# A change to a kernel

A Trainium2 kernel in raw Bass. Each change is traced through the code before it is run; then its result is given, and at the end why.

## The inputs

The reference program's inputs, by name, type and shape:

~~~text
L0_attn_x: float32 [4, 2048, 512]
L0_attn_W_kv_down: float32 [512, 128]
L0_attn_W_k_up: float32 [128, 512]
L0_attn_W_v_up: float32 [128, 512]
L0_attn_W_q: float32 [512, 512]
L0_attn_W_q_rope: float32 [512, 32]
L0_attn_W_k_rope: float32 [128, 32]
L0_attn_W_o: float32 [512, 512]
L0_ffn_W_r: float32 [512, 512]
L0_ffn_W_k: float32 [512, 512]
L0_ffn_W_v: float32 [512, 512]
L0_ffn_mu_r: float32 [512]
L0_ffn_mu_k: float32 [512]
L0_c: float32 [4, 512]
L0_wmod: float32 [512, 3072]
~~~

## The kernel

This version passes the check below. Parts that the changes do not touch are left out, as marked.

~~~python
from contextlib import ExitStack
import concourse.bass as bass
from concourse import mybir
F32 = mybir.dt.float32
F32R = mybir.dt.float32r
BF16 = mybir.dt.bfloat16
ALU = mybir.AluOpType
ACT = mybir.ActivationFunctionType
AX_X = mybir.AxisListType.X
P = 128
NB, T, D = 4, 2048, 512
NH, HD, DR = 16, 32, 32
DC = 128
CH = 512
NCH = NB * T // CH
TCH = T // CH
NC = D // P
TB = CH // P
GH = P // HD
NG = NH // GH
NU = NG * NB
SCALE = (HD + DR) ** -0.5
EPS = 1e-5
MASKED = -1e30
def as_f32(ap):
    return ap.bitcast(F32)
def waits(eng, *pairs):
    pairs = [(sem, v if isinstance(v, int) else eng.snap(v)) for sem, v in pairs]
    for sem, v in pairs:
        eng.wait_ge(sem, v)
def wait_alone(eng, sem, value, mark):
    eng.wait_ge(sem, value)
    eng.sem_inc(mark, 1)
def three_pass(mm, out, stat, mov, first=True, last=True):
    mm(out, stat[0], mov[0], start=first, stop=False)
    mm(out, stat[1], mov[0], start=False, stop=False)
    return mm(out, stat[0], mov[1], start=False, stop=last)
def setup(nc, keep, dram, scratch, prj):
    with ExitStack() as ctx:
        sb = lambda n, s, d: ctx.enter_context(nc.sbuf_tensor("mod_" + n, s, d))
        sem = lambda n: ctx.enter_context(nc.semaphore("mod_" + n))
# ... lines 42 to 45 left out
        rows = sb("rows", [NB, 4, D], F32)
        graw, gabs, gate = (sb(n, [NB, 2, D], F32) for n in ("graw", "gabs", "gate"))
        ps_col = ctx.enter_context(nc.psum_tensor("mod_ps_col", [P, 4, NC, NB], F32))
        ps_row = ctx.enter_context(nc.psum_tensor("mod_ps_row", [NB, 6, D], F32))
        c_in, w_in = sem("c_in"), [sem(f"w_in{part}") for part in range(6)]
        e_done, v_chain, s_ready = sem("e_done"), sem("v_chain"), sem("s_ready")
        col_ready, row_ready, gate_ready, gate_stored = sem("col_ready"), sem("row_ready"), sem("gate_ready"), sem("gate_stored")
        fill, filled, rows_ready = sem("fill"), sem("filled"), sem("rows_ready")
        w_hi, w_lo = sem("w_hi"), sem("w_lo")
        block = ctx.enter_context(nc.Block())
        @block.sync
        def _(sp):
            for c in range(NC):
                sp.dma_start(c_t[:, c, :], dram["c"][:, c * P:(c + 1) * P].rearrange("b p -> p b"), allow_slow_non_contiguous=True).then_inc(c_in, 16)
            for part in COLUMN_PARTS + GATE_PARTS:
                cols = slice(part * D, (part + 1) * D)
                sp.dma_start(wmod[:, :, cols], dram["wmod"].rearrange("(c p) n -> p c n", p=P)[:, :, cols]).then_inc(w_in[part], 16)
# ... lines 63 to 67 left out
        def _(act):
# ... lines 69 to 73 left out
        @block.gpsimd
        def _(pool):
            pool.memset(keep["ident_f"][:], 0.0).then_inc(fill, 1)
            pool.memset(keep["ident_b"][:], 0.0).then_inc(fill, 1)
            pool.memset(keep["mask_kq"][:], 0.0).then_inc(fill, 1)
            pool.memset(keep["mask_qk"][:], 0.0).then_inc(fill, 1)
            pool.wait_ge(fill, 4)
            for name in ("ident_f", "ident_b"):
                pool.affine_select(out=keep[name][:], in_=keep[name][:], compare_op=ALU.not_equal, fill=1.0,
                                   base=0, pattern=[[-1, P]], channel_multiplier=1).then_inc(filled, 1)
# ... lines 84 to 90 stand in the diff
            def link(ins):
                links[0] += 1
                ins.then_inc(v_chain, 1)
                dve.wait_ge(v_chain, links[0])
            dve.memset(keep["minus_half"][:], -0.5)
            dve.memset(keep["ones32"][:], 1.0)
            link(dve.memset(keep["carry_flag"][:], 1.0))
            for n in range(0, NCH, TCH):
                dve.memset(keep["carry_flag"][:, n:n + 1], 0.0)
            dve.wait_ge(e_done, 1)
            link(dve.tensor_scalar(e_t[:], e_t[:], 1.0, None, ALU.add))
            link(dve.reciprocal(e_t[:], e_t[:]))
            dve.tensor_tensor(s_t[:], c_t[:], e_t[:], ALU.mult).then_inc(s_ready, 1)
            for i, part in enumerate(COLUMN_PARTS):
                dve.wait_ge(row_ready, i + 1)
                dve.tensor_copy(rows[:, i, :], ps_row[:, part, :]).then_inc(rows_ready, 1)
            dve.wait_ge(col_ready, 4)
            for i, plus in enumerate((0.0, 1.0, 0.0, 1.0)):
                for b in range(NB):
                    dve.tensor_scalar(keep["mod"][:, i, :, b * TCH:(b + 1) * TCH],
                                      ps_col[:, i, :, b:b + 1].broadcast_to([P, NC, TCH]), plus, None, ALU.add)
# ... lines 112 to 116 left out
            link(dve.tensor_scalar(graw[:], graw[:], -1.0, None, ALU.add))
            dve.scalar_tensor_tensor(out=gate[:], in0=gabs[:], scalar=0.25, in1=graw[:],
                                     op0=ALU.max, op1=ALU.mult).then_inc(gate_ready, 1)
            for i, (raw, (hi, lo)) in enumerate(prj["weights"]):
                dve.wait_ge(w_hi, i + 1)
                dve.tensor_tensor(lo[:], raw[:], as_f32(hi[:]), ALU.subtract).then_inc(w_lo, 1)
        @block.tensor
        def _(pe):
            pe.wait_ge(s_ready, 1)
            for part in COLUMN_PARTS + GATE_PARTS:
                pe.wait_ge(w_in[part], 16)
                for c in range(NC):
                    mm = pe.matmul(ps_row[:, part, :], s_t[:, c, :], wmod[:, c, part * D:(part + 1) * D],
                                   start=(c == 0), stop=(c == NC - 1))
                mm.then_inc(row_ready, 1)
            pe.wait_ge(filled, 4)
            for i in range(4):
                pe.wait_ge(rows_ready, i + 1)
                for c in range(NC):
                    mm = pe.transpose(ps_col[:, i, c, :], rows[:, i, c * P:(c + 1) * P], keep["ident_f"][0:NB, 0:NB])
                mm.then_inc(col_ready, 1)
# ... lines 138 to 140 left out
def load_projection(sp, dram, prj):
    w_in, x_v = prj["w_in"], dram["x"].rearrange("b (t m p) d -> (b t) p m d", m=TB, p=P)
    sp.dma_start(prj["x_sb"][:], x_v[0]).then_inc(prj["x_in"], 16)
    (draw, _), (qrraw, _), (wraw, _), (krraw, _), (upraw, _) = prj["weights"]
    sp.dma_start(draw[:], dram["w_down"].rearrange("(c p) n -> p c n", p=P)).then_inc(w_in, 16)
    qr = dram["w_qr"].rearrange("(c p) n -> p c n", p=P)
    sp.dma_start(qrraw[:, :, 0:DR], qr).then_inc(w_in, 16)
    sp.dma_start(qrraw[:, :, DR:DR + DR // 2], qr[:, :, DR // 2:]).then_inc(w_in, 16)
    sp.dma_start(qrraw[:, :, DR + DR // 2:], qr[:, :, 0:DR // 2]).then_inc(w_in, 16)
    sp.dma_start(wraw[:], dram["w_q"].rearrange("(c p) n -> p c n", p=P)).then_inc(w_in, 16)
    sp.dma_start(krraw[:, 0:DR], dram["w_kr"]).then_inc(w_in, 16)
    sp.dma_start(krraw[:, DR:DR + DR // 2], dram["w_kr"][:, DR // 2:]).then_inc(w_in, 16)
    sp.dma_start(krraw[:, DR + DR // 2:], dram["w_kr"][:, 0:DR // 2]).then_inc(w_in, 16)
# ... lines 154 to 156 left out
def projection_buffers(nc, ctx):
    sb = lambda n, s, d: ctx.enter_context(nc.sbuf_tensor("prj_" + n, s, d))
    pair = lambda n, s: (sb(n + "_hi", s, F32R), sb(n + "_lo", s, F32R))
    weights = [(sb(n + "_raw", s, F32), pair(n, s)) for n, s in (
        ("w_down", [P, NC, DC]), ("w_qr", [P, NC, 2 * DR]), ("w_q", [P, NC, D]), ("w_kr", [P, 2 * DR]), ("w_up", [P, 2, D]))]
    prj = {"weights": weights, "x_sb": sb("x_sb", [P, TB, D], F32),
           "rot_tab": sb("rot_tab", [2 * DR, CH], F32)}
    for n in ("w_in", "x_in", "tab_in"):
        prj[n] = ctx.enter_context(nc.semaphore("prj_" + n))
    return prj
def projection(nc, keep, dram, scratch, prj):
    with ExitStack() as ctx:
        sb = lambda n, s, d: ctx.enter_context(nc.sbuf_tensor("prj_" + n, s, d))
        sem = lambda n: ctx.enter_context(nc.semaphore("prj_" + n))
# ... lines 171 to 183 left out
        rot_a, rot_b = sb("rot_a", [DR, 2, CH], F32), sb("rot_b", [DR, 2, CH], F32)
        rot_f = sb("rot_f", [DR, 2, CH], F32)
        rot = pair("rot", [DR, 2, CH])
        ps_t = ctx.enter_context(nc.psum_tensor("prj_ps_t", [P, NC, CH], F32))
        ps = ctx.enter_context(nc.psum_tensor("prj_ps_proj", [P, 4, CH], F32))
# ... lines 189 to 197 left out
        IDX = {g: i for i, g in enumerate(GRP)}
        USES = [len(range(s, NGRP, 4)) for s in range(4)]
        HI = {g: i + 1 for i, g in enumerate(g for g in GRP if g not in ("qr", "kr") and g[0] != "v")}
# ... lines 201 to 208 left out
        sp_mark, dve_mark = sem("sp_mark"), sem("dve_mark")
        block = ctx.enter_context(nc.Block())
        @block.sync
        def _(sp):
# ... lines 213 to 219 left out
            def body(n, load_x, load_tab):
                if load_x:
                    wait_alone(sp, xn_ready, TB * (n + 1) + TB, sp_mark)
                    sp.dma_start(x_sb[:], x_v[n + 2]).then_inc(x_in, 16)
                wait_alone(sp, hi_ready, len(HI) * n + HI["q3"], sp_mark)
                sp.dma_start(to["q_hi"][n], as_f32(q[0][:])).then_inc(st_q, 16)
                wait_alone(sp, *was_taken("q3", n), sp_mark)
                wait_alone(sp, *was_taken("q2", n), sp_mark)
                wait_alone(sp, *was_taken("q1", n), sp_mark)
                wait_alone(sp, *was_taken("q0", n), sp_mark)
                sp.dma_start(to["q_lo"][n], as_f32(q[1][:])).then_inc(st_q, 16)
                wait_alone(sp, rot_hi, 2 * n + 2, sp_mark)
                if load_tab:
                    sp.dma_start(rot_tab[:], dram["rope"][n + 1]).then_inc(tab_in, 16)
                for j in range(2):
                    sp.dma_start(to_r[0][j][n], as_f32(rot[0][:, j, None, :]).broadcast_to([DR, NG, CH])).then_inc(st_r, 16)
                wait_alone(sp, rot_lo, 2 * n + 2, sp_mark)
                for j in range(2):
                    sp.dma_start(to_r[1][j][n], as_f32(rot[1][:, j, None, :]).broadcast_to([DR, NG, CH])).then_inc(st_r, 16)
                wait_alone(sp, hi_ready, len(HI) * n + HI["k3"], sp_mark)
                sp.dma_start(to["k_hi"][n], as_f32(k[0][:])).then_inc(st_k, 16)
                for g in ("k3", "k2", "k1", "k0"):
                    wait_alone(sp, *was_taken(g, n), sp_mark)
                sp.dma_start(to["k_lo"][n], as_f32(k[1][:])).then_inc(st_k, 16)
                for g in ("v0", "v1", "v2", "v3"):
                    wait_alone(sp, *was_taken(g, n), sp_mark)
# ... lines 246 to 253 left out
        def _(dve):
            for t in taken:
                dve.sem_inc(t, 1)
            def layernorm(n):
# ... lines 258 to 260 left out
                wait_alone(dve, bn_done, TB * n + TB, dve_mark)
# ... lines 262 to 264 left out
                dve.tensor_scalar(veps[:], mv[:, :, 1], EPS, None, ALU.add).then_inc(veps_done, 1)
# ... lines 266 to 272 left out
            def modulate(n, reuse):
                for c in range(NC):
# ... lines 275 to 277 left out
                    dve.tensor_scalar(h_f[:, c, :], ps_t[:, c, :], keep["mod"][:, 1, c, bass.ds(n, 1)],
                                      keep["mod"][:, 0, c, bass.ds(n, 1)], ALU.mult, ALU.add).then_inc(hf_ready, 1)
            def rotate(g, j, n, reuse):
# ... lines 281 to 284 left out
                dve.tensor_tensor(rot_a[:, j, :], ps[0:DR, b, :], rot_tab[0:DR, :], ALU.mult).then_inc(rot_mul, 1)
                dve.tensor_tensor(rot_b[:, j, :], ps[DR:2 * DR, b, :], rot_tab[DR:2 * DR, :], ALU.mult).then_inc(taken[b], 1)
# ... lines 287 to 290 left out
                dve.tensor_tensor(rot_f[:, j, :], rot_a[:, j, :], rot_b[:, j, :], ALU.add).then_inc(rot_sum, 1)
            def low_part(g, dst, hi, n, store, per):
# ... lines 293 to 296 left out
                dve.tensor_tensor(dst, ps[:, b, :], as_f32(hi), ALU.subtract).then_inc(taken[b], 1)
# ... lines 298 to 325 left out
        def _(act):
# ... lines 327 to 333 left out
            def high_part(g, dst, n, store, per):
# ... lines 335 to 337 left out
                act.copy(dst, ps[:, IDX[g] % 4, :]).then_inc(hi_ready, 1)
# ... lines 339 to 347 left out
            def body(n, nxt):
# ... lines 349 to 360 left out
                for c in range(NC):
                    if nxt:
# ... lines 363 to 372 left out
        def _(pool):
            def inv_std(n):
                pool.wait_ge(veps_done, n + 1)
                pool.tensor_tensor(rstd[:], veps[:], keep["minus_half"][:], ALU.pow).then_inc(rstd_done, 1)
            def low_h(n):
                for c in range(NC):
                    pool.wait_ge(hhi_ready, NC * n + c + 1)
                    pool.tensor_tensor(h[1][:, c, :], h_f[:, c, :], as_f32(h[0][:, c, :]), ALU.subtract).then_inc(hlo_ready, 1)
            def low_rotary(j, n):
                pool.wait_ge(rot_hi, 2 * n + j + 1)
                pool.tensor_tensor(rot[1][:, j, :], rot_f[:, j, :], as_f32(rot[0][:, j, :]), ALU.subtract).then_inc(rot_lo, 1)
            def body(n, nxt):
                if nxt:
# ... lines 386 to 388 left out
                if nxt:
# ... lines 390 to 396 left out
        def _(pe):
            mm = pe.matmul
            def transposes(n, reuse):
# ... lines 400 to 402 left out
                for c in range(NC):
                    for m in range(TB):
                        last = pe.transpose(ps_t[:, c, m * P:(m + 1) * P], xn[:, m, c * P:(c + 1) * P], keep["ident_f"][:])
                    last.then_inc(t_ready, 1)
            def over_channels(g, w, lo_col, width, n):
                pe.wait_ge(*bank_free(g, n))
                for c in range(NC):
                    if IDX[g] == 0:
                        pe.wait_ge(hlo_ready, NC * n + c + 1)
                    last = three_pass(mm, ps[0:width, IDX[g] % 4, :],
                                      [a[:, c, lo_col:lo_col + width] for a in w], [a[:, c, :] for a in h],
                                      first=(c == 0), last=(c == NC - 1))
                last.then_inc(grp_ready, 1)
            def from_latent(g, stat, mov, width, n):
                pe.wait_ge(*bank_free(g, n))
                three_pass(mm, ps[0:width, IDX[g] % 4, :], stat, mov).then_inc(grp_ready, 1)
            def body(n, nxt):
# ... lines 420 to 422 left out
                over_channels("qr", w_qr, 0, 2 * DR, n)
                product_q(0)
                pe.wait_ge(*was_taken("c", n))
                from_latent("kr", [a[:] for a in w_kr], [a[:] for a in ckv], 2 * DR, n)
# ... lines 427 to 430 left out
                if nxt:
                    transposes(n + 1, True)
                product_q(3)
                product_k(2)
                product_k(3)
                for m in range(TB):
                    from_latent(f"v{m}", [a[:, m * P:(m + 1) * P] for a in ckv], [a[:, 1, :] for a in w_up], P, n)
            transposes(0, False)
            with pe.Fori(0, NCH - 1) as n:
                body(n, True)
            body(NCH - 1, False)
STEPS = [TB * (j + 1) for j in range(TCH)]
# ... lines 443 to 450 stand in the diff
    return CH - max(0, s - FIRST[j] - TB * j) * P
def sum_shares():
    out = []
    for j, owners in enumerate(SHARE_OF):
        mine = [i for i, o in enumerate(owners) if o == "G"]
        if mine:
# ... lines 457 to 463 stand in the diff
    if s == NSTEP:
        return CH // 2
    return step_width(s) * (2 if any(s - FIRST[j] in (2, 3) for j in range(1, TCH)) else 5) // 5
def max_schedule():
    plan = {s: [] for s in range(NSTEP + 1)}
    pieces = [max_pieces(j) for j in range(TCH)]
    own = [it for it in pieces[2] if not for_next(it)] + pieces[3]
    ahead = pieces[0] + [it for it in pieces[2] if for_next(it)] + pieces[1]
    for items, steps in ((own, range(1, 22)), (ahead, range(23, NSTEP + 1))):
        seen, done = 0, 0
        for s in steps:
            seen += room(s)
            upto = len(items) * seen // sum(map(room, steps))
            plan[s] += items[done:upto]
            done = upto
    for j in range(TCH):
        last = max(s for s in plan if pieces[j][-1] in plan[s])
        plan[min(last + 1, NSTEP)].append((j, "turn"))
    return plan
def attention(nc, keep, scratch):
    with ExitStack() as ctx:
        sb = lambda n, s, d: ctx.enter_context(nc.sbuf_tensor("att_" + n, s, d))
        sem = lambda n: ctx.enter_context(nc.semaphore("att_" + n))
        k_a = sb("k_a", [P, GH, T], F32R)
        k_b = sb("k_b", [2 * HD + 1, GH, T], F32R)
        q_a = [sb(f"q_a{j}", [P, GH, CH], F32R) for j in range(TCH)]
        q_b = [sb(f"q_b{j}", [2 * HD + 1, GH, CH], F32R) for j in range(TCH)]
        v = sb("v", [P, TCH, TB, P], F32)
        probs = [sb(f"probs{i}", [P, GH, CH], F32) for i in range(RING)]
        k_next = sb("k_next", [P, GH, CH], F32R)
        sum_g = sb("sum_g", [P, GH, CH], F32)
        piece_max = sb("piece_max", [P, TCH, GH * TB, TCH], F32)
        row_max = sb("row_max", [P, TCH, GH * TB], F32)
        neg_max = sb("neg_max", [GH * TB, TCH, P], F32R)
        o_raw, rden, o_sb = (sb(n, [P, CH], F32) for n in ("o_raw", "rden", "o_sb"))
# ... lines 499 to 505 stand in the diff
        m_in = [sem(f"m_in{j}") for j in range(TCH)]
        scores_ready = sem("scores_ready")
        probs_ready = sem("probs_ready")
        pv_done = sem("pv_done")
        sum_added = sem("sum_added")
        o_copied = sem("o_copied")
        den_ready = sem("den_ready")
        rden_ready = sem("rden_ready")
        kn_in = sem("kn_in")
        o_ready = sem("o_ready")
        o_stored = sem("o_stored")
        piece_ready, piece_taken = sem("piece_ready"), sem("piece_taken")
# ... lines 518 to 520 left out
        ORDER = [item for s in range(NSTEP + 1) for item in PLAN[s]]
        AHEAD = (max_pieces(0) + [(0, "turn")] + max_pieces(1) + [it for it in max_pieces(2) if for_next(it)]
                 + [(1, "turn")])
        NPIECE = len(ORDER)
        assert NSTEP % RING == 0
        NAHEAD = len(AHEAD)
        SHARES = sum_shares()
        def heads_ready(u, s, hh):
            return GH * (NSTEP * u + s) + hh + 1 + SBANKS
        def summed(u, j, i):
            return len(SHARES) * (u + 1) + next(n for n, (jj, steps) in enumerate(SHARES) if jj == j and i in steps) + 1
        CLOSED = [j for j in range(TCH) if set(SHARE_OF[j]) != {"T"}]
        def denominators_ready(u, j):
            if j not in CLOSED:
                return pv_done, NSTEP * u + FIRST[j] + STEPS[j] + RING
            return den_ready, len(CLOSED) * u + CLOSED.index(j) + 2
        DEN_AT = {min(FIRST[j] + STEPS[j] + 1, NSTEP): j for j in range(TCH)}
        STEP_OF = [(j, i) for j in range(TCH) for i in range(STEPS[j])]
        def kept_items(s, nxt):
            return [it for it in PLAN[s] if nxt or not for_next(it)]
        def turned(u, j):
# ... lines 542 to 548 stand in the diff
            heads = {a: scratch[a].rearrange("n (h r) t -> n r h t", h=GH) for a in ("q_hi", "q_lo", "k_hi", "k_lo")}
            def rotary(a, i):
                return scratch[a][i][:, None, :].broadcast_to([DR, GH, CH])
            def load_q(u, j):
                i = TCH * u + j
                for row, src in ((0, heads["q_hi"][i]), (HD, rotary("qr_hi", i)),
                                 (2 * HD, heads["q_hi"][i]), (3 * HD, rotary("qr_hi", i))):
# ... lines 556 to 573 stand in the diff
                wait_alone(sp, piece_taken, turned(u, j), sp_mark)
                sp.dma_start(as_f32(q_b[j][2 * HD:2 * HD + 1, :, :]).rearrange("o h (r t) -> o (h r) t", t=P),
                             as_f32(neg_max[:, j, :])).then_inc(m_in[j], 16)
            def store_o(u, j):
                wait_alone(sp, o_ready, TCH * u + j + 2, sp_mark)
                sp.dma_start(scratch["o"][TCH * u + j], o_sb[:]).then_inc(o_stored, 16)
            def body(u, nxt):
                if nxt:
                    load_k_next(u + 1)
                for j in range(TCH - 1):
                    if j >= 1:
                        place_max(u, j + 1)
                    if nxt:
                        wait_alone(sp, scores_ready, GH * (NSTEP * u + FIRST[j] + STEPS[j]), sp_mark)
                        load_q(u + 1, j)
                    store_o(u, j)
                if nxt:
                    for j in range(TCH):
                        wait_alone(sp, scores_ready, GH * (NSTEP * u + FIRST[TCH - 1] + TB * (j + 1)), sp_mark)
                        load_k(u + 1, j)
                        wait_alone(sp, pv_done, NSTEP * u + FIRST[TCH - 1] + TB * (j + 1) + RING, sp_mark)
# ... lines 595 to 599 left out
                if nxt:
# ... lines 601 to 613 left out
        def _(act):
            act.sem_inc(probs_ready, SBANKS)
            act.sem_inc(o_copied, 1)
            def exponentials(u, j, i):
                s = FIRST[j] + i
                c0 = max(0, i - TB * j) * P
                old = (s - RING) % NSTEP
                for hh in range(GH):
                    act.wait_ge(scores_ready, GH * (NSTEP * u + s) + hh + 1)
                    if hh == 0:
                        need = [(pv_done, NSTEP * u + s + 1)]
                        if SHARE_OF[STEP_OF[old][0]][STEP_OF[old][1]] != "T":
                            need.append((sum_added, summed(u if s >= RING else u - 1, *STEP_OF[old])))
                        waits(act, *need)
                    act.activation(probs[s % RING][:, hh, c0:CH], ps_s[(GH * s + hh) % SBANKS][:, c0:CH], ACT.Exp,
                                   scale=SCALE).then_inc(probs_ready, 1)
            def take_output(u, j):
                act.wait_ge(pv_done, NSTEP * u + FIRST[j] + STEPS[j] + RING)
# ... lines 632 to 636 left out
                        exponentials(u, j, i)
                        if i == 0 and j:
                            take_output(u, j - 1)
                take_output(u, TCH - 1)
            with act.Fori(0, NU) as u:
                body(u)
        @block.vector
        def _(dve):
            dve.sem_inc(o_ready, 1)
            dve.sem_inc(o_stored, 1)
# ... lines 647 to 662 stand in the diff
            def invert(u, j, r):
                if r == 0:
                    waits(dve, denominators_ready(u, j), (o_ready, TCH * u + j + 1))
                dve.reciprocal(rden[:, r * P:(r + 1) * P], ps_d[:, r * P:(r + 1) * P]).then_inc(rden_ready, 1)
            def normalise(u, j):
                waits(dve, (rden_ready, TB * (TCH * u + j + 2)), (o_copied, TCH * u + j + 2), (o_stored, 16 * (TCH * u + j) + 1))
                dve.tensor_tensor(o_sb[:], o_raw[:], rden[:], ALU.mult).then_inc(o_ready, 1)
            def body(u, nxt):
                place = NAHEAD
                extras = {s: [] for s in range(NSTEP + 1)}
                for s, j in DEN_AT.items():
                    for r in range(TB):
                        extras[min(s + 1 + r // 2, NSTEP)].append(lambda j=j, r=r: invert(u, j, r))
                    extras[min(s + 2, NSTEP)].append(lambda j=j: normalise(u, j))
                for s in range(NSTEP + 1):
                    items, extra = kept_items(s, nxt), extras[s]
                    for n in range(len(extra) + 1):
                        part = items[len(items) * n // (len(extra) + 1):len(items) * (n + 1) // (len(extra) + 1)]
                        if s == NSTEP:
                            part = items if n == 0 else []
                        maxima(u, part, place)
                        place += len(part)
# ... lines 685 to 691 left out
        def _(pool):
            pool.sem_inc(sum_added, len(SHARES))
            pool.sem_inc(den_ready, 1)
            pool.memset(as_f32(k_b[2 * HD:2 * HD + 1, :, :]), 1.0).then_inc(ones_ready, 1)
            def body(u):
                for j, steps in SHARES:
                    s = FIRST[j] + steps[-1]
                    c0 = CH - step_width(s)
                    new = probs[s % RING][:, :, c0:CH]
                    pool.wait_ge(probs_ready, heads_ready(u, s, GH - 1))
                    if len(steps) == 2:
                        pool.wait_ge(den_ready, len(CLOSED) * u + CLOSED.index(j) + 1)
                        pool.tensor_tensor(sum_g[:], probs[(FIRST[j] + steps[0]) % RING][:], new, ALU.add).then_inc(sum_added, 1)
                    else:
                        pool.wait_ge(sum_added, summed(u, j, steps[0]) - 1)
                        pool.tensor_tensor(sum_g[:, :, c0:CH], sum_g[:, :, c0:CH], new, ALU.add).then_inc(sum_added, 1)
            with pool.Fori(0, NU) as u:
                body(u)
        @block.tensor
        def _(pe):
            mm = pe.matmul
# ... lines 713 to 761 stand in the diff
                              start=start, stop=stop, skip_group_check=True)
                return last
            ones = lambda hh: keep["ones32"][:]
            def weighted_values(u, j, i):
                s = FIRST[j] + i
                c0 = max(0, i - TB * j) * P
                pe.wait_ge(probs_ready, heads_ready(u, s, GH - 1))
                if i == 0:
                    pe.wait_ge(o_copied, TCH * u + j + 1)
                if i == TB * j:
                    pe.wait_ge(v_in[j], 16 * u + 16)
                last = over_keys(ps_o, lambda hh: v[:, i // TB, i % TB, hh * HD:(hh + 1) * HD], probs[s % RING],
                                 start=(i == 0), stop=(i == STEPS[j] - 1), c0=c0)
                if SHARE_OF[j][i] == "T":
                    first = i == SHARE_OF[j].index("T")
                    if first:
                        pe.wait_ge(rden_ready, TB * (TCH * u + j + 1))
                    last = over_keys(ps_d, ones, probs[s % RING], start=first,
                                     stop=(j not in CLOSED and i == STEPS[j] - 1), c0=c0)
                last.then_inc(pv_done, 1)
            def close_denominators(u, j):
                if "T" not in SHARE_OF[j]:
                    pe.wait_ge(rden_ready, TB * (TCH * u + j + 1))
                pe.wait_ge(sum_added, summed(u, j, SHARE_OF[j].rindex("G")))
                last = over_keys(ps_d, ones, sum_g, start=("T" not in SHARE_OF[j]), stop=True)
                last.then_inc(den_ready, 1)
            def body(u, nxt):
                place = NAHEAD
# ... lines 790 to 806 stand in the diff
            for place, item in enumerate(AHEAD):
                maximum(0, item, place, 0)
            pe.wait_ge(ones_ready, 1)
            with pe.Fori(0, NU - 1) as u:
                body(u, True)
            body(NU - 1, False)
def feedforward(nc, keep, dram, scratch, out):
    with ExitStack() as ctx:
        sb = lambda n, s, d: ctx.enter_context(nc.sbuf_tensor("ffn_" + n, s, d))
        sem = lambda n: ctx.enter_context(nc.semaphore("ffn_" + n))
# ... lines 817 to 836 left out
        ps_t = ctx.enter_context(nc.psum_tensor("ffn_ps_t2", [P, NC, CH], F32))
        ps = ctx.enter_context(nc.psum_tensor("ffn_ps_ffn", [P, 4, CH], F32))
# ... lines 839 to 851 left out
        mix_ready, mix_hi, mix_lo = ([sem(f"{a}_{g}") for g in "rk"] for a in ("mix_ready", "mix_hi", "mix_lo"))
# ... lines 853 to 855 left out
        IDX = {g: i for i, g in enumerate(GRP)}
# ... lines 857 to 868 left out
        dve_mark, pool_mark, sp_mark = sem("dve_mark"), sem("pool_mark"), sem("sp_mark")
        block = ctx.enter_context(nc.Block())
        @block.sync
        def _(sp):
# ... lines 873 to 891 left out
            def body(n, ahead):
                if ahead:
                    wait_alone(sp, att_lo, NG * (n + 2), sp_mark)
                    sp.dma_start(att_f[:], att_v[n + 2]).then_inc(att_in, 16)
                    wait_alone(sp, x1_ready, TB * (n + 2), sp_mark)
                    sp.dma_start(x_sb[:], x_v[n + 2]).then_inc(x_in, 16)
                wait_alone(sp, y_ready, TB * n + TB + 1, sp_mark)
# ... lines 899 to 905 left out
        def _(dve):
# ... lines 907 to 909 left out
            def weight_low(i):
                w = (w_o, w_r, w_k, w_v)[i]
                dve.wait_ge(w_hi, i + 1)
                dve.tensor_tensor(w[1][:], ps_t[:] if i else w_raw[0][:], as_f32(w[0][:]), ALU.subtract).then_inc(w_lo, 1)
# ... lines 914 to 920 left out
            def layernorm(n):
# ... lines 922 to 924 left out
                wait_alone(dve, bn_done, TB * n + TB, dve_mark)
# ... lines 926 to 928 left out
                dve.tensor_scalar(veps[:], mv[:, :, 1], EPS, None, ALU.add).then_inc(veps_done, 1)
# ... lines 930 to 941 left out
            def modulate(n, c):
                dve.wait_ge(t_ready, NC * n + c + 1)
                dve.tensor_scalar(h2[:, c, 1:1 + CH], ps_t[:, c, :], keep["mod"][:, 3, c, bass.ds(n, 1)],
                                  keep["mod"][:, 2, c, bass.ds(n, 1)], ALU.mult, ALU.add).then_inc(h2_ready, 1)
# ... lines 946 to 950 left out
            def mix(n, c, j):
# ... lines 952 to 955 left out
                dve.scalar_tensor_tensor(out=mix_f[:, c % 2, j, :], in0=diff[:, c, :], scalar=mu[:, j, c:c + 1],
                                         in1=h2[:, c, 0:CH], op0=ALU.mult, op1=ALU.add).then_inc(mix_ready[j], 1)
            def mix_low(n, c, j):
                dst = (mix_r, mix_k)[j]
# ... lines 960 to 1018 left out
        def _(act):
# ... lines 1020 to 1024 left out
            def mix_high(n, j):
                dst = (mix_r, mix_k)[j]
                for c in range(NC):
                    act.wait_ge(mix_ready[j], NC * n + c + 1)
                    act.copy(dst[0][:, c, :], mix_f[:, c % 2, j, :]).then_inc(mix_hi[j], 1)
# ... lines 1030 to 1070 left out
        def _(pool):
            def low_attention(n):
                for g in range(NG):
                    pool.wait_ge(att_hi, NG * n + g + 1)
                    pool.tensor_tensor(att[1][:, g, :], att_f[:, g, :], as_f32(att[0][:, g, :]), ALU.subtract).then_inc(att_lo, 1)
            def residual(n):
                for m in range(TB):
                    pool.wait_ge(x_in, 16 * n + 16)
                    pool.wait_ge(*o_taken(m, n))
                    pool.tensor_tensor(x1[:, m, :], x1[:, m, :], x_sb[:, m, :], ALU.add).then_inc(x1_ready, 1)
            def inv_std(n):
                pool.wait_ge(veps_done, n + 1)
                pool.tensor_tensor(rstd[:], veps[:], keep["minus_half"][:], ALU.pow).then_inc(rstd_done, 1)
            def body(n, nxt, after):
# ... lines 1085 to 1089 left out
                if nxt:
                    residual(n + 1)
                    inv_std(n + 1)
                for m in range(NC):
                    pool.wait_ge(act_hi, NC * n + m + 1)
                    pool.tensor_tensor(kact[1][:, m, :], act_f[:, m % 2, :], as_f32(kact[0][:, m, :]), ALU.subtract).then_inc(act_lo, 1)
                for m in range(TB):
                    pool.wait_ge(*was_taken(f"v{m}", n))
                    pool.wait_ge(x1_copied, TB * n + m + 2)
                    pool.tensor_tensor(x1_kept[:, m, :], x1_kept[:, m, :], gate_r[:, m, :], ALU.add).then_inc(y_ready, 1)
# ... lines 1100 to 1111 left out
        def _(pe):
            mm = pe.matmul
            def token_rows(g, act_pair, w, m, n, low_ready):
                pe.wait_ge(*bank_free(g, n))
                for c in range(NC):
                    if m == 0:
                        pe.wait_ge(low_ready, NC * n + c + 1)
                    last = three_pass(mm, ps[:, m, :], [a[:, c, m * P:(m + 1) * P] for a in act_pair],
                                      [a[:, c, :] for a in w], first=(c == 0), last=(c == NC - 1))
                last.then_inc(grp_ready, 1)
            def attention_out(n, reuse):
                pe.wait_ge(att_lo, NG * n + NG)
                for m in range(TB):
                    if reuse:
                        pe.wait_ge(*bank_free(f"o{m}", n - 1))
                    for c in range(NG):
                        last = three_pass(mm, ps[:, m, :], [a[:, c, m * P:(m + 1) * P] for a in att],
                                          [a[:, c, :] for a in w_o], first=(c == 0), last=(c == NG - 1))
                    last.then_inc(grp_ready, 1)
            def transposes(n, reuse):
# ... lines 1132 to 1134 left out
                for c in range(NC):
                    for m in range(TB):
                        last = pe.transpose(ps_t[:, c, m * P:(m + 1) * P], xn[:, m, c * P:(c + 1) * P], keep["ident_f"][:])
                    last.then_inc(t_ready, 1)
            def keys(m, n):
                pe.wait_ge(*bank_free(f"k{m}", n))
                for c in range(NC):
                    last = three_pass(mm, ps[:, m, :], [a[:, c, m * P:(m + 1) * P] for a in w_k],
                                      [a[:, c, :] for a in mix_k], first=(c == 0), last=(c == NC - 1))
                last.then_inc(grp_ready, 1)
            def body(n, nxt):
                for m in range(TB):
                    token_rows(f"r{m}", mix_r, w_r, m, n, mix_lo[0])
                if nxt:
                    attention_out(n + 1, True)
                pe.wait_ge(mix_lo[1], NC * (n + 1))
                for m in range(NC):
                    keys(m, n)
                if nxt:
# ... lines 1154 to 1156 left out
            for i in (1, 2, 3):
# ... lines 1158 to 1163 left out
                for c in range(NC):
                    for m in range(NC):
                        last = pe.transpose(ps_t[:, c, m * P:(m + 1) * P], w_raw[i][:, m, c * P:(c + 1) * P], keep["ident_f"][:])
                    last.then_inc(w_turned, 1)
# ... lines 1168 to 1172 left out
def rope_table():
    import numpy as np
    inv_freq = (np.float32(1.0) / np.float32(10000.0) ** (np.arange(0, DR, 2, dtype=np.float32) / np.float32(DR))).astype(np.float32)
    angle = np.outer(np.arange(T, dtype=np.float32), inv_freq).astype(np.float32).T
    cos, sin = np.cos(angle), np.sin(angle)
    rows = np.concatenate([cos, cos, -sin, sin], axis=0).astype(np.float32)
    chunks = rows.reshape(2 * DR, TCH, CH).transpose(1, 0, 2)
    return np.ascontiguousarray(np.tile(chunks, (NB, 1, 1)))
def adaln_block(nc, dram, out):
    def scratch_of(name, shape):
        return nc.dram_tensor(name, shape, F32, kind="Internal").ap()
    slots = NG * NCH
    scratch = {a: scratch_of("s_" + a, (slots, P, CH)) for a in ("q_hi", "q_lo", "k_hi", "k_lo", "o")}
    scratch["v"] = scratch_of("s_v", (slots, P, TB, P))
    scratch["gate"] = scratch_of("s_gate", (NB, 2, D))
    for a in ("qr_hi", "qr_lo", "kr_hi", "kr_lo"):
        scratch[a] = scratch_of("s_" + a, (slots, DR, CH))
    with ExitStack() as ctx:
# ... lines 1191 to 1197 stand in the diff
        }
        with ExitStack() as first:
            prj = projection_buffers(nc, first)
            setup(nc, keep, dram, scratch, prj)
            projection(nc, keep, dram, scratch, prj)
        attention(nc, keep, scratch)
        feedforward(nc, keep, dram, scratch, out)
_INS = {
    "x": "L0_attn_x", "w_down": "L0_attn_W_kv_down", "w_kup": "L0_attn_W_k_up", "w_vup": "L0_attn_W_v_up",
    "w_q": "L0_attn_W_q", "w_qr": "L0_attn_W_q_rope", "w_kr": "L0_attn_W_k_rope", "w_o": "L0_attn_W_o",
# ... lines 1208 to 1210 left out
def kernel(**inputs):
# ... lines 1212 to 1217 left out
    for short, name in _INS.items():
# ... lines 1219 to 1228 left out
~~~

## The check

Each version is built for the chip and then run in the instruction-level simulator with its race detector on. The run must end, and the outputs must be finite and agree with the reference within bounds. A version can fail by a data race, a semaphore race, a deadlock, NaN or inf, wrong values, a read of memory that it has not written, or a refusal by the build. The simulator fills memory that was never written with NaN and refuses most reads of bytes that still belong to an earlier tile. The race detector takes semaphore waits and drains, with what follows from them, as order. Queue order serves between TensorE's matmuls and transposes, except in the row-tile case below; on another engine it does not order a compute instruction's write after an earlier compute instruction's read, whatever the distance. It also counts as data races, when nothing orders them, two engines on one PSUM bank and 32-partition quadrant, reads included; two matmuls from different row tiles of one tiling mode into one bank and quadrant; and two Pool instructions in which different Q7 cores both read or both write the same 16 partitions, the cores being counted from each operand's start partition. A wait on an engine's compute instruction covers its earlier compute instructions. Most reads of SBUF or PSUM bytes last written under another tensor's name are refused, padding included.

## Change 1, to the kernel above

~~~diff
--- before.py
+++ after.py
@@ -84,7 +84,7 @@
             pool.affine_select(out=keep["mask_kq"][:], in_=keep["mask_kq"][:], compare_op=ALU.is_ge, fill=MASKED,
                                base=0, pattern=[[1, P]], channel_multiplier=-1).then_inc(filled, 1)
             pool.affine_select(out=keep["mask_qk"][:], in_=keep["mask_qk"][:], compare_op=ALU.is_ge, fill=MASKED,
-                               base=0, pattern=[[-1, P]], channel_multiplier=1).then_inc(filled, 1)
+                               base=CH - P, pattern=[[-1, CH]], channel_multiplier=1).then_inc(filled, 1)
         @block.vector
         def _(dve):
             links = [0]
@@ -443,8 +443,9 @@
 FIRST = [sum(STEPS[:j]) for j in range(TCH)]
 NSTEP = sum(STEPS)
 RING = 5
-SBANKS = 3
-MBANKS = 3
+SBANKS = 2
+MSLOTS = 2
+KR = HD + DR
 SHARE_OF = ("TTTT", "GGGTGGGG", "GGGTGGGTGGGG", "GGGTGGGTGGGTGGGG")
 def step_width(s):
     j = max(j for j in range(TCH) if FIRST[j] <= s)
@@ -457,7 +458,7 @@
             out += [(j, (mine[0], mine[1]))] + [(j, (i,)) for i in mine[2:]]
     return out
 def max_pieces(j):
-    return [(j, hh, r, kc) for kc in range(j + 1) for hh in range(GH) for r in range(TB)]
+    return [(j, hp, r, kc) for kc in range(j + 1) for hp in range(GH // 2) for r in range(TB)]
 def for_next(item):
     return item[0] < 2 or (item[0] == 2 and item[-1] == 0)
 def room(s):
@@ -499,7 +500,7 @@
         ps_s = [ctx.enter_context(nc.psum_tensor(f"att_ps_s{i}", [P, CH], F32)) for i in range(SBANKS)]
         ps_o = ctx.enter_context(nc.psum_tensor("att_ps_o", [P, CH], F32))
         ps_d = ctx.enter_context(nc.psum_tensor("att_ps_d", [P, CH], F32))
-        ps_m = ctx.enter_context(nc.psum_tensor("att_ps_m", [P, MBANKS, CH], F32))
+        ps_m = ctx.enter_context(nc.psum_tensor("att_ps_m", [P, MSLOTS, 2, CH], F32))
         q_in = [sem(f"q_in{j}") for j in range(TCH)]
         k_in = [sem(f"k_in{j}") for j in range(TCH)]
         v_in = [sem(f"v_in{j}") for j in range(TCH)]
@@ -542,7 +543,7 @@
             if isinstance(u, int) and u == 0 and j < 2:
                 return AHEAD.index((j, "turn")) + 1
             return NPIECE * (u - 1 if j < 2 else u) + NAHEAD + ORDER.index((j, "turn")) + 1
-        sp_mark = sem("sp_mark")
+        sp_mark, dve_mark = sem("sp_mark"), sem("dve_mark")
         block = ctx.enter_context(nc.Block())
         @block.sync
         def _(sp):
@@ -556,18 +557,19 @@
                     sp.dma_start(as_f32(q_a[j][row:row + HD, :, :]), src).then_inc(q_in[j], 16)
                 for row, src in ((0, heads["q_lo"][i]), (HD, rotary("qr_lo", i))):
                     sp.dma_start(as_f32(q_b[j][row:row + HD, :, :]), src).then_inc(q_in[j], 16)
+            def load_keys(dst, i, done):
+                for odd in range(2):
+                    hi_at, lo_at = (KR, 0) if odd else (0, KR)
+                    for row, src in ((hi_at, heads["k_hi"][i]), (hi_at + HD, rotary("kr_hi", i)),
+                                     (lo_at, heads["k_lo"][i]), (lo_at + HD, rotary("kr_lo", i))):
+                        sp.dma_start(as_f32(dst[row:row + HD, odd::2, :]), src[:, odd::2, :]).then_inc(done, 16)
             def load_k(u, j):
                 i = TCH * u + j
-                for row, src in ((0, heads["k_hi"][i]), (HD, rotary("kr_hi", i)),
-                                 (2 * HD, heads["k_lo"][i]), (3 * HD, rotary("kr_lo", i))):
-                    sp.dma_start(as_f32(k_a[row:row + HD, :, j * CH:(j + 1) * CH]), src).then_inc(k_in[j], 16)
+                load_keys(k_a[:, :, j * CH:(j + 1) * CH], i, k_in[j])
                 for row, src in ((0, heads["k_hi"][i]), (HD, rotary("kr_hi", i))):
                     sp.dma_start(as_f32(k_b[row:row + HD, :, j * CH:(j + 1) * CH]), src).then_inc(k_in[j], 16)
             def load_k_next(u):
-                i = TCH * u
-                for row, src in ((0, heads["k_hi"][i]), (HD, rotary("kr_hi", i)),
-                                 (2 * HD, heads["k_lo"][i]), (3 * HD, rotary("kr_lo", i))):
-                    sp.dma_start(as_f32(k_next[row:row + HD, :, :]), src).then_inc(kn_in, 16)
+                load_keys(k_next[:], TCH * u, kn_in)
             def load_v(u, j):
                 sp.dma_start(v[:, j, :, :], scratch["v"][TCH * u + j]).then_inc(v_in[j], 16)
             def place_max(u, j):
@@ -647,16 +649,28 @@
             dve.sem_inc(rden_ready, TB)
             def maxima(u, items, place):
                 for n, item in enumerate(items):
-                    j, seq, bank = item[0], NPIECE * u + place + n, (place + n) % MBANKS
-                    dve.wait_ge(piece_ready, seq + 1)
+                    j, seq, slot = item[0], NPIECE * u + place + n, (place + n) % MSLOTS
+                    if item[-1] == j:
+                        wait_alone(dve, piece_ready, seq + 1, dve_mark)
+                    else:
+                        dve.wait_ge(piece_ready, seq + 1)
                     if item[1] == "turn":
-                        dve.tensor_scalar(neg_max[:, j, :], ps_m[0:GH * TB, bank, 0:P], -1.0, None,
+                        dve.tensor_scalar(neg_max[:, j, :], ps_m[0:GH * TB, slot, 0, 0:P], -1.0, None,
                                           ALU.mult).then_inc(piece_taken, 1)
                         continue
-                    _, hh, r, kc = item
-                    width = CH if kc < j else (r + 1) * P
-                    dve.tensor_reduce(piece_max[:, j, hh * TB + r, kc:kc + 1], ps_m[:, bank, 0:width], AX_X,
-                                      ALU.max).then_inc(piece_taken, 1)
+                    _, hp, r, kc = item
+                    if kc < j:
+                        first = 2 * hp * TB + r
+                        dve.tensor_reduce(piece_max[:, j, first:first + TB + 1:TB, kc], ps_m[:, slot, :, :], AX_X,
+                                          ALU.max).then_inc(piece_taken, 1)
+                    else:
+                        width = (r + 1) * P
+                        for odd in range(2):
+                            at = (2 * hp + odd) * TB + r
+                            last = dve.tensor_tensor_reduce(ps_m[:, slot, odd, 0:width], ps_m[:, slot, odd, 0:width],
+                                                            keep["mask_qk"][:, CH - width:CH], 1.0, MASKED, ALU.add, ALU.max,
+                                                            piece_max[:, j, at, kc:kc + 1])
+                        last.then_inc(piece_taken, 1)
                     if item == max_pieces(j)[-1]:
                         dve.wait_ge(piece_taken, seq + 1)
                         dve.tensor_reduce(row_max[:, j, :], piece_max[:, j, :, 0:j + 1], AX_X, ALU.max).then_inc(max_ready, 1)
@@ -713,49 +727,57 @@
             pe.sem_inc(pv_done, RING)
             def loads(u):
                 return 6 * 16 * (u + 1)
+            def key_loads(u):
+                return 10 * 16 * (u + 1)
             def maximum(unit, item, place, u):
-                j, bank = item[0], place % MBANKS
-                if place >= MBANKS:
-                    used = place - MBANKS
-                    if NAHEAD <= place < NAHEAD + MBANKS:
-                        used = max(used, max(p for p in range(NAHEAD, NAHEAD + NPIECE) if p % MBANKS == bank) - NPIECE)
+                j, slot = item[0], place % MSLOTS
+                if place >= MSLOTS:
+                    used = place - MSLOTS
+                    if NAHEAD <= place < NAHEAD + MSLOTS:
+                        used = max(used, max(p for p in range(NAHEAD, NAHEAD + NPIECE) if p % MSLOTS == slot) - NPIECE)
                     pe.wait_ge(piece_taken, NPIECE * unit + used + 1)
                 if item[1] == "turn":
                     pe.wait_ge(max_ready, TCH * u + j + 1)
-                    pe.transpose(ps_m[0:GH * TB, bank, 0:P], row_max[:, j, :], keep["ident_f"][:]).then_inc(piece_ready, 1)
+                    pe.transpose(ps_m[0:GH * TB, slot, 0, 0:P], row_max[:, j, :], keep["ident_f"][:]).then_inc(piece_ready, 1)
                     return
-                _, hh, r, kc = item
-                if hh == 0 and r == 0:
+                _, hp, r, kc = item
+                if hp == 0 and r == 0:
                     if kc == 0:
                         pe.wait_ge(q_in[j], loads(u))
                     if for_next(item) and kc == 0:
-                        pe.wait_ge(kn_in, 4 * 16 * (u + 1))
+                        pe.wait_ge(kn_in, 8 * 16 * (u + 1))
                     else:
-                        pe.wait_ge(k_in[kc], loads(u))
+                        pe.wait_ge(k_in[kc], key_loads(u))
                 width = CH if kc < j else (r + 1) * P
-                keys = k_next[:, hh, 0:width] if for_next(item) and kc == 0 else k_a[:, hh, kc * CH:kc * CH + width]
-                last = mm(ps_m[:, bank, 0:width], q_a[j][:, hh, r * P:(r + 1) * P], keys, start=True, stop=(kc < j))
-                if kc == j:
-                    last = mm(ps_m[:, bank, width - P:width], keep["ident_b"][:], keep["mask_qk"][:], start=False, stop=True)
+                for odd in range(2):
+                    hh, rows = 2 * hp + odd, slice(KR * odd, KR * odd + KR)
+                    keys = k_next[rows, hh, 0:width] if for_next(item) and kc == 0 else k_a[rows, hh, kc * CH:kc * CH + width]
+                    last = mm(ps_m[:, slot, odd, 0:width], q_a[j][rows, hh, r * P:(r + 1) * P], keys, start=True, stop=True)
                 last.then_inc(piece_ready, 1)
-            def scores(u, j, i, hh):
+            def scores(u, j, i, hp):
                 s = FIRST[j] + i
-                at, bank = GH * s + hh, (GH * s + hh) % SBANKS
                 c0 = max(0, i - TB * j) * P
-                used = at - SBANKS if at >= SBANKS else max(k for k in range(GH * NSTEP) if k % SBANKS == bank) - GH * NSTEP
-                need = [(probs_ready, GH * NSTEP * u + used + 1 + SBANKS)]
-                if i == 0 and hh == 0:
-                    need.append((m_in[j], 16 * u + 16))
-                if i == TB * j and hh == 0:
-                    need.append((k_in[j], loads(u)))
-                waits(pe, *need)
-                out = ps_s[bank]
                 diagonal = i >= TB * j
-                mm(out[:, c0:CH], k_a[:, hh, i * P:(i + 1) * P], q_a[j][:, hh, c0:CH], start=True, stop=False)
-                last = mm(out[:, c0:CH], k_b[:, hh, i * P:(i + 1) * P], q_b[j][:, hh, c0:CH], start=False, stop=not diagonal)
-                if diagonal:
-                    last = mm(out[:, c0:c0 + P], keep["ident_b"][:], keep["mask_kq"][:], start=False, stop=True)
-                last.then_inc(scores_ready, 1)
+                if i == 0 and hp == 0:
+                    pe.wait_ge(m_in[j], 16 * u + 16)
+                if i == TB * j and hp == 0:
+                    pe.wait_ge(k_in[j], key_loads(u))
+                for odd in range(2):
+                    hh = 2 * hp + odd
+                    at, bank = GH * s + hh, (GH * s + hh) % SBANKS
+                    used = at - SBANKS if at >= SBANKS else max(k for k in range(GH * NSTEP) if k % SBANKS == bank) - GH * NSTEP
+                    waits(pe, (probs_ready, GH * NSTEP * u + used + 1 + SBANKS))
+                    out = ps_s[bank]
+                    if diagonal and odd:
+                        mm(out[:, c0:c0 + P], keep["ident_b"][:], keep["mask_kq"][:], start=True, stop=False, skip_group_check=True)
+                    mm(out[:, c0:CH], k_a[:, hh, i * P:(i + 1) * P], q_a[j][:, hh, c0:CH], start=not (diagonal and odd), stop=False,
+                       skip_group_check=diagonal)
+                    last = mm(out[:, c0:CH], k_b[:, hh, i * P:(i + 1) * P], q_b[j][:, hh, c0:CH], start=False,
+                              stop=bool(odd) or not diagonal, skip_group_check=diagonal)
+                    if diagonal and not odd:
+                        last = mm(out[:, c0:c0 + P], keep["ident_b"][:], keep["mask_kq"][:], start=False, stop=True,
+                                  skip_group_check=True)
+                    last.then_inc(scores_ready, 1)
             def over_keys(out, stat, mov, start, stop, c0=0):
                 for hh in range(GH):
                     last = mm(out[hh * HD:(hh + 1) * HD, c0:CH], stat(hh), mov[:, hh, c0:CH],
@@ -790,17 +812,15 @@
                 before = None
                 for s in range(NSTEP + 1):
                     j, i = STEP_OF[s] if s < NSTEP else (TCH, 0)
-                    parts = [lambda hh=hh: scores(u, j, i, hh) for hh in range(GH) if s < NSTEP]
+                    if s < NSTEP:
+                        scores(u, j, i, 0)
                     if before:
-                        parts.append(lambda: weighted_values(u, *before))
-                    items = kept_items(s, nxt)
-                    if s == NSTEP:
-                        parts = [lambda: None] * (len(items) - 1) + parts
-                    for n, part in enumerate(parts):
-                        part()
-                        for it in items[len(items) * n // len(parts):len(items) * (n + 1) // len(parts)]:
-                            maximum(u, it, place, u + 1 if for_next(it) else u)
-                            place += 1
+                        weighted_values(u, *before)
+                    if s < NSTEP:
+                        scores(u, j, i, 1)
+                    for it in kept_items(s, nxt):
+                        maximum(u, it, place, u + 1 if for_next(it) else u)
+                        place += 1
                     if DEN_AT.get(s) in CLOSED:
                         close_denominators(u, DEN_AT[s])
                     before = (j, i)
@@ -1191,7 +1211,7 @@
         sb = lambda n, s, d: ctx.enter_context(nc.sbuf_tensor(n, s, d))
         keep = {
             "ident_f": sb("ident_f", [P, P], F32), "ident_b": sb("ident_b", [P, P], BF16),
-            "mask_kq": sb("mask_kq", [P, P], BF16), "mask_qk": sb("mask_qk", [P, P], BF16),
+            "mask_kq": sb("mask_kq", [P, P], BF16), "mask_qk": sb("mask_qk", [P, CH], F32),
             "ones32": sb("ones32", [P, HD], F32), "minus_half": sb("minus_half", [P, TB], F32),
             "carry_flag": sb("carry_flag", [P, NCH], F32),
             "mod": sb("mod", [P, 4, NC, NCH], F32),
~~~

### Trace

1. The hunks in order.
- Setup: `mask_qk` `affine_select` gets `base=CH - P`, pattern `[[-1, CH]]`.
- Constants: `SBANKS` 3→2, `MBANKS`→`MSLOTS = 2`, new `KR = 64`.
- `max_pieces`: head pairs `hp` replace heads.
- `ps_m` becomes `[P, 2, 2, CH]`.
- A `dve_mark` semaphore is added.
- SP: `load_keys` swaps hi and lo rows for odd heads; `k_in` gets 10 DMAs, `kn_in` 8.
- DVE `maxima`: one reduce over two banks, or two masked `tensor_tensor_reduce` on the diagonal.
- PE: `maximum` uses row halves; `scores` takes a head pair; the step order is fixed as scores, values, scores, maxima.
- `keep["mask_qk"]` becomes F32 `[P, CH]`.

2. Mask values. An element survives when 384 + p − col ≥ 0. The read is `mask_qk[:, CH - width:CH]`. With r=0, width 128, local column c is col 384+c, kept for c ≤ p. With r=3, width 512, kept for c ≤ 384+p. Both are the causal edge for query r·128+p. The memset covers the whole tensor and Pool waits `fill, 4`. Is DVE's later read ordered? Pool's four `filled` increments precede PE's `wait_ge(filled, 4)`, then `col_ready`, on which DVE waits for 4. Closed.

3. Space. Attention per partition: `k_a`, `k_b`, four `q_a`, four `q_b` are 4 × 32768 = 131072; `v` 8192; `probs` 40960; `k_next` and `sum_g` 16384; `piece_max` 1024; `row_max` 256; `neg_max` 2048; three output buffers 6144. Sum 206080. `keep` is 512+256+256+2048+128+16+64+1024 = 4304. Total 210384, against about 212992 (208 KiB, the Trainium skill's SBUF page). It fits. The projection and feedforward totals cannot be formed, since their buffers are left out; growth there is 1792 bytes. PSUM is 2+1+1+4 = 8 banks, exactly full.

4. Key placement. Even heads: hi at rows 0–63, lo at 64–127; odd heads the reverse. `q_a` holds q_hi and qr_hi in both halves, so the full contraction in `scores` still sums q_hi·k_hi + q_hi·k_lo. `maximum` takes rows 0–63 for even and 64–127 for odd: the hi part each time. The maximum loses the low correction; does that shift outputs? The same `neg_max` row enters every score of a query, so numerator and denominator scale alike. Closed. All 128 rows of each parity are written: 4 DMAs × 2 heads each.

5. Counts. `load_k` issues 8 + 2 DMAs, 160 per unit: `key_loads(u)` is 160(u+1). `load_k_next` gives 128, and the wait is `8 * 16 * (u + 1)`. `q_in` keeps 6.

6. Row tiles. Could tiles 0 and 64 meet in one bank? `ps_m[:, slot, odd, :]` gives each parity its own 2 KiB bank, so even pieces write bank 0 of a slot and odd pieces bank 1. The full-height turn transpose writes bank 0 only after a `piece_taken` wait. DVE waits on the odd matmul's increment; the tensor-engine page says matmuls complete in program order, so the even one is covered.

7. Slots. Pieces are 8, 16, 24, 32, plus 4 turns: `NPIECE` 84. `NAHEAD` is 8+1+16+8+1 = 34. Both even, so slot parity continues across units. Place 2 waits for `piece_taken` ≥ 1. Place 34: used 32, and the previous unit's last even place 116 − 84 = 32, agreeing. Last unit: only own items, starting at 34. DVE's in-place PSUM write is also after the earlier DVE read of that slot, through `piece_taken`, PE, then `piece_ready`.

8. DVE operands. `piece_max[:, j, first:first + TB + 1:TB, kc]` for hp=1, r=3 is 11 and 15, which are heads 2 and 3 at r=3. Input `[P, 2, 512]` reduces to `[P, 2]`. On the diagonal, in0 is PSUM F32, in1 SBUF F32, output PSUM F32: one PSUM input, 4-byte write, as the PSUM page demands. `piece_max[:, j, at, kc:kc + 1]` is `[P, 1]`. The accumulator starts from `MASKED` and uses max, adding the mask first. The increment sits on the second instruction and covers the first. `row_max` then waits `piece_taken, seq + 1`. For a turn, `item[-1]` is a string, so it takes the plain wait. The argument order of `tensor_tensor_reduce` cannot be confirmed from printed lines; it reads out, in0, in1, scale, initial, ops, accumulator, which is consistent.

9. Scores groups. Odd diagonal: the mask matmul starts with `start=True` on columns c0..c0+P, clearing the bank's bits; the `k_a` matmul with `start=False` adds there and overwrites the clear columns beyond. `k_b` then adds everywhere. Even diagonal keeps the old order. Both give mask plus scores.

10. Deadlock over `ps_s`. Heads 0 and 1 of step s need exponentials of heads 2 and 3 of step s−1; these need only scores of s−1 and values through s−6. Heads 2 and 3 need exponentials (s,0) and (s,1), needing values through s−5. PE issued values s−1 between. At i=0, `weighted_values` waits `o_copied`; for j > 0 ACT takes the previous output after all four exponentials of that step (for j = 0 before them, at the end of the previous unit), and PE has issued those scores and the previous values. No cycle.

11. Deadlock over maxima. `own` has 48 items over rooms totalling 7856. By step 8 seen is 2712, 48·2712//7856 = 16, so j=2 ends at step 8 and turns at 9, before its `m_in` wait at step 12. j=3 ends at 21, turns at 22, before 24. Ahead: room total 7192; item 25, the first needing the new `k_in[1]`, falls at step 35 (seen 5656), while SP loads that chunk after scores through step 31. Next-unit q of j=2 is needed from item 9, near step 28, and loaded after step 23's scores. DVE's inversions wait on denominators closed one step earlier on PE, so PE never depends on the later DVE item first. At step 40 DVE does all items before its inversions and PE all items before closing: the orders match.

12. Overwrites. Is `piece_max` column rewritten while `row_max` reads it? The read leads to `max_ready`, the PE turn, `piece_ready`, and DVE's wait before later pieces. `k_next` reload for a later unit follows the previous turns: `place_max` waits on `piece_taken` of the last turn, though its tail call is in left-out lines.

13. Weighing. No fault was found. The riskiest access is the in-place `tensor_tensor_reduce` on `ps_m`; it is closed by PE's `pe.wait_ge(piece_taken, NPIECE * unit + used + 1)` and DVE's `wait_alone(dve, piece_ready, seq + 1, dve_mark)`. What remains is builder acceptance of that instruction and unseen space in the other phases. The forecast is a pass.

Verdict before the run: it passes the check (chance of passing: 77 in 100).

### Result

The version passed the check. It also gave the right result on a Trainium2 chip.

## Why change 1 passed

A near version failed with a data race:

~~~text
RaceCondition: Single-core race (core 0)
WRITE(att_masked) without proper synchronization with prior op WRITE(att_masked) which is DVE instruction #554, but this WRITE is only synchronized with DVE instructions through #553.
Prior Instruction I-2669 : DVE TENSOR_TENSOR_REDUCE_ADD_MAX out=[dt.float32@att_masked_set:[[512, 128], [1, 128]], dt.float32@att_piece_max_set:[[256, 128], [1, 1]]] in=[dt.float32@att_ps_m_set:[[2048, 128], [1, 128]], dt.float32@mask_qk_set+384:[[512, 128], [1, 128]], -1000000000000000000000000000000, 1] isa_opcode=174 verify=True op_name=TENSOR_TENSOR_REDUCE_ADD_MAX rd1_en=True subdim=0 shape=CustomDveShape.TTSS imm2=0.0 row=1 perf_max=0 stateful=False 
[cut]
~~~

From that version to this one:

~~~diff
--- before.py
+++ after.py
@@ -498,5 +498,4 @@
         neg_max = sb("neg_max", [GH * TB, TCH, P], F32R)
         o_raw, rden, o_sb = (sb(n, [P, CH], F32) for n in ("o_raw", "rden", "o_sb"))
-        masked = sb("masked", [P, CH], F32)
         ps_s = [ctx.enter_context(nc.psum_tensor(f"att_ps_s{i}", [P, CH], F32)) for i in range(SBANKS)]
         ps_o = ctx.enter_context(nc.psum_tensor("att_ps_o", [P, CH], F32))
@@ -669,5 +668,5 @@
                         for odd in range(2):
                             at = (2 * hp + odd) * TB + r
-                            last = dve.tensor_tensor_reduce(masked[:, 0:width], ps_m[:, slot, odd, 0:width],
+                            last = dve.tensor_tensor_reduce(ps_m[:, slot, odd, 0:width], ps_m[:, slot, odd, 0:width],
                                                             keep["mask_qk"][:, CH - width:CH], 1.0, MASKED, ALU.add, ALU.max,
                                                             piece_max[:, j, at, kc:kc + 1])
~~~

The riskiest place is the diagonal branch of `maxima`, where two `dve.tensor_tensor_reduce` instructions run back to back with no wait between them. Each must write a full-width result besides its `piece_max` column. The passing version writes it over its own input, `ps_m[:, slot, odd, 0:width]`. `odd` 0 and `odd` 1 are different 2 KiB banks, so the twins share no output bytes.

A slot returns only through a chain: `last.then_inc(piece_taken, 1)`, then PE's `pe.wait_ge(piece_taken, NPIECE * unit + used + 1)`, the new matmuls, and `wait_alone(dve, piece_ready, seq + 1, dve_mark)`. That orders the next DVE write of the bank after the last one.

The near version sent both results to one scratch, `masked[:, 0:width]`. The message names I-2669: 128 columns, `att_ps_m_set` at offset 0, `mask_qk_set+384`, `att_piece_max_set` at offset 0, so the even head of the first diagonal piece, DVE #554. The second write, synchronised only through #553, is cut; likely it is the odd twin. The deciding rule comes from the message: DVE issue order alone does not order two writes to the same bytes. Whether that race would harm a chip is not run; no printed line reads `masked`.

The trace in hindsight. Step 7 decides it: the in-place write follows the slot's earlier use through `piece_taken`, PE and `piece_ready`. Step 6 supplies the separate bank per parity, though it was argued for row tiles and the adjacent DVE twins were not compared outright.

Step 11 is false in "denominators closed one step earlier on PE": chunk 0 is not in `CLOSED` and waits on `pv_done`, and chunk 3 closes in step 40 itself. The conclusion stands.

Step 10 is false in "these need only scores of s−1 and values through s−6": where the step that last used the `probs` slot is not marked "T", `exponentials` also waits for Pool's `sum_added`. The pass shows no cycle there.

The sums recount: 206080, 4304, 210384, `NPIECE` 84, `NAHEAD` 34, rooms 7856 and 7192. Step 12's `k_next` reload rested on left-out lines, step 8's argument order on a guess. The pass settles builder acceptance, that argument order, and the unseen space of the other phases.

To carry over. When a fused VectorE reduce must also write a full-width result, check where that result lands: adjacent instructions sharing one scratch need a wait between them, while separate banks already recycled by a semaphore chain do not.
